# A change to a kernel

A Trainium2 kernel in Tile for eight cores. Each change is traced through the code before it is run; then its result is given, and at the end why.

## The inputs

From the reference program:

~~~python
kernel_name = 'mk_seq_preln_d1_jaxref_r4_4c3b13'
_drawn_inputs = setup_float32
def setup_float32(seed: int=0):
    np.random.seed(seed)
    _w = jnp.asarray
    def _L0_attn_setup():
        import jax, jax.numpy as jnp
        import numpy as np
        B, L, D = (8, 1024, 256)
        EPS = 1e-05
        key = jax.random.key(0)
        ks = jax.random.split(key, 8)
        s = 0.02
        return {'x': jax.random.normal(ks[0], (B, L, D), dtype=jnp.float32), 'decay': jnp.full((D,), 0.9, dtype=jnp.float32), 'Wr': jax.random.normal(ks[1], (D, D), dtype=jnp.float32) * s, 'br': jnp.zeros((D,), dtype=jnp.float32), 'Wg': jax.random.normal(ks[2], (D, D), dtype=jnp.float32) * s, 'bg': jnp.zeros((D,), dtype=jnp.float32), 'Wo': jax.random.normal(ks[3], (D, D), dtype=jnp.float32) * s, 'bo': jnp.zeros((D,), dtype=jnp.float32), 'ln_w': jnp.ones((D,), dtype=jnp.float32), 'ln_b': jnp.zeros((D,), dtype=jnp.float32)}
    _L0_attn_in = _L0_attn_setup()
    def _L0_ffn_setup():
        import jax, jax.numpy as jnp
        import numpy as np
        NUM_HEADS = 16
        TOP_K = 2
        key = jax.random.key(0)
        ks = jax.random.split(key, 5)
        B, S, D, E = (4, 512, 256, 8)
        scale = 0.02
        return {'x': jax.random.normal(ks[0], (B, S, D), dtype=jnp.float32), 'W_qkv': jax.random.normal(ks[1], (D, 3 * D), dtype=jnp.float32) * scale, 'b_qkv': jnp.zeros((3 * D,), dtype=jnp.float32), 'W_gate': jax.random.normal(ks[2], (D, E), dtype=jnp.float32) * scale, 'b_gate': jnp.zeros((E,), dtype=jnp.float32), 'W_experts': jax.random.normal(ks[3], (E, D, D), dtype=jnp.float32) * scale, 'b_experts': jnp.zeros((E, D), dtype=jnp.float32)}
    _L0_ffn_in = _L0_ffn_setup()
    _d = {'L0_attn_x': _L0_attn_in['x'], 'L0_attn_decay': _L0_attn_in['decay'], 'L0_attn_Wr': _L0_attn_in['Wr'], 'L0_attn_br': _L0_attn_in['br'], 'L0_attn_Wg': _L0_attn_in['Wg'], 'L0_attn_bg': _L0_attn_in['bg'], 'L0_attn_Wo': _L0_attn_in['Wo'], 'L0_attn_bo': _L0_attn_in['bo'], 'L0_attn_ln_w': _L0_attn_in['ln_w'], 'L0_attn_ln_b': _L0_attn_in['ln_b'], 'L0_ffn_W_qkv': _L0_ffn_in['W_qkv'], 'L0_ffn_b_qkv': _L0_ffn_in['b_qkv'], 'L0_ffn_W_gate': _L0_ffn_in['W_gate'], 'L0_ffn_b_gate': _L0_ffn_in['b_gate'], 'L0_ffn_W_experts': _L0_ffn_in['W_experts'], 'L0_ffn_b_experts': _L0_ffn_in['b_experts']}
    _x0 = _d['L0_attn_x']
    _d['L0_attn_x'] = jax.random.normal(jax.random.fold_in(jax.random.key(0), 1), (4, 2048, 256), dtype=_x0.dtype)
    del _x0
    return _d
def setup_float32(seed=0):
    import zlib
    import numpy as np
    out = dict(_drawn_inputs(seed))
    spreads = {'L0_attn_decay': (0.8999999761581421, 0.2),
     'L0_attn_br': (0.0, 0.1),
     'L0_attn_bg': (0.0, 0.447),
     'L0_attn_bo': (0.0, 0.1),
     'L0_attn_ln_w': (1.0, 0.2),
     'L0_attn_ln_b': (0.0, 0.1),
     'L0_ffn_b_qkv': (0.0, 0.1),
     'L0_ffn_b_gate': (0.0, 0.1),
     'L0_ffn_b_experts': (0.0, 0.349)}
    factors = {}
    for name, (base, spread) in spreads.items():
        noise = np.random.default_rng([zlib.crc32(name.encode()), seed]).standard_normal(out[name].shape)
        drawn = base * np.exp(spread * noise) if base else spread * noise
        out[name] = jnp.asarray(drawn.astype(out[name].dtype))
    for name, factor in factors.items():
        out[name] = (out[name] * factor).astype(out[name].dtype)
    return out
def setup_inputs():
    return {k: jnp.asarray(v).astype(jnp.bfloat16) for k, v in setup_float32(0).items()}
~~~

## The kernel

This version passes the check below. Lines that stand in the diff are not repeated here, as marked.

~~~python
# ... lines 1 to 9 stand in the diff
D = 256
TOK = L // NC
W = 64
T = TOK + W
H = 16
HD = 16
VW = 17
E = 8
# ... lines 18 to 32 stand in the diff
    v, s, g, pe = nc.vector, nc.scalar, nc.gpsimd, nc.tensor
# ... lines 34 to 43 stand in the diff
        pp = st.enter_context(tc.sbuf_pool(name="probs", bufs=4))
        kvp = st.enter_context(tc.sbuf_pool(name="kv", bufs=2))
# ... lines 46 to 116 stand in the diff
                n *= k
            t = scp.tile([128, 1536 if dtype == F32 else 3072], dtype, name="sc")
            a = t[:, 0:n]
            if len(shape) == 3:
                a = a.rearrange("p (a b) -> p a b", a=shape[1])
# ... lines 122 to 145 stand in the diff
                g.tensor_copy(lnbb[:, c, :], cols[:, 4, c:c + 1].to_broadcast([128, 128]))
            ps = big_psum([128, 2, D], F32)
            for c in range(2):
                pe.matmul(ps[:, 0, :], lhsT=meanm[:], rhs=wot1[:, c, :], start=(c == 0), stop=(c == 1))
            for c in range(2):
                v.tensor_tensor(woc[:, c, :], wot1[:, c, :], ps[:, 0, :], OP.subtract)
            ps = big_psum([128, 2, D], F32)
            for c in range(2):
# ... lines 154 to 191 stand in the diff
                for k in range(2):
                    pe.matmul(zp, lhsT=wgT[:, k, cs], rhs=xT[:, k, :], start=(k == 0), stop=(k == 1))
# ... lines 194 to 222 stand in the diff
                    pe.transpose(yp[:, i, c * 128:(c + 1) * 128], cur[:, c, W + 1 + i * 128:W + 1 + (i + 1) * 128], ident[:])
            sty = wp.tile([128, 2, 6], F32, name="sty")
# ... lines 225 to 271 stand in the diff
                cc.remote_dma_broadcast_einops(kall[:].rearrange("p r a b -> p r (a b)"), kpay[:].rearrange("p a b -> p (a b)"), remote_sem=recv, repeat="R p f -> S p R f")
# ... lines 273 to 287 stand in the diff
                cc.remote_dma_broadcast_einops(vall[:], vpay[:], remote_sem=recv, repeat="R p f -> S p R f")
# ... lines 289 to 301 stand in the diff
            xT2, x1 = S["xT2"], S["x1"]
            gp = small_psum([128, 2, E], F32)
            for i in range(2):
                for c in range(2):
                    pe.matmul(gp[:, i, :], lhsT=xT2[:, c, i * 128:(i + 1) * 128], rhs=wgate[:, c, :], start=(c == 0), stop=False)
                pe.matmul(gp[:, i, :], lhsT=ones[:], rhs=bgate[:], start=False, stop=True)
            lg = wp.tile([128, 2, E], F32, name="lg")
            v.tensor_copy(lg[:], gp)
            top = wp.tile([128, 2, 8], F32, name="top")
            for i in range(2):
# ... lines 312 to 329 stand in the diff
            cT = wp.tile([E, TOK], BF, name="cT")
            v.tensor_copy(cT[:].rearrange("e (a b) -> e a b", a=2), tp)
            yield
            mps = small_psum([128, 2, D], F32)
# ... lines 334 to 423 stand in the diff
~~~

## The check

Each version is built for the chip and then run in the instruction-level simulator with its race detector on. The run must end, and the outputs must be finite and agree with the reference within bounds. A version can fail by a data race, a semaphore race, a deadlock, NaN or inf, wrong values, a read of memory that it has not written, or a refusal by the build. The simulator fills memory that was never written with NaN and refuses most reads of bytes that still belong to an earlier tile. Tile gives a tile its slot at its first write; tiles of one tag take their slots in the order in which the code first writes them, while other ready work may be reordered; a deadlock over slots is found when the kernel is built.

## Change 1, to the kernel above

~~~diff
--- before.py
+++ after.py
@@ -1,9 +1,13 @@
+from collections import deque
+from contextlib import ExitStack
 import numpy as np
 from concourse import bass, mybir
 BF = mybir.dt.bfloat16
 F32 = mybir.dt.float32
 ACT = mybir.ActivationFunctionType
 OP = mybir.AluOpType
+AX = mybir.AxisListType
+ENG = mybir.EngineType
 NC = 8
 NB = 4
 L = 2048
@@ -18,15 +22,9 @@
 EPS = 1e-5
 NFLAG = 12
 ITERS = 3
+STEP = 3
 def input_shard_spec():
     return {}
-def _consts():
-    p = np.arange(128)
-    even = ((p % 32) < 16).astype(np.float32)
-    c = np.stack([even, 1.0 - even], axis=1)
-    m = np.ones((NC, 128), np.float32)
-    m[0] = 0.0
-    return c, m
 def kernel(tc, ins, outs):
     nc = tc.nc
     out = outs[0]
@@ -34,10 +32,12 @@
     x = ins["L0_attn_x"]
     pid = nc.partition_id()
     group = [list(range(NC))]
-    even_np, rank_np = _consts()
-    even_d = nc.inline_tensor(even_np, name="even_odd_rows")
-    rank_d = nc.inline_tensor(rank_np, name="rank_mask")
-    from contextlib import ExitStack
+    p = np.arange(128)
+    even = ((p % 32) < 16).astype(np.float32)
+    eo_d = nc.inline_tensor(np.stack([even, 1.0 - even], axis=1), name="even_odd_rows")
+    rm = np.ones((NC, 128), np.float32)
+    rm[0] = 0.0
+    rank_d = nc.inline_tensor(rm, name="rank_mask")
     with ExitStack() as st:
         cp = st.enter_context(tc.sbuf_pool(name="const", bufs=1))
         wp = st.enter_context(tc.sbuf_pool(name="work", bufs=2))
@@ -46,71 +46,7 @@
         scp = st.enter_context(tc.psum_pool(name="scores", bufs=2))
         avp = st.enter_context(tc.psum_pool(name="av", bufs=1))
         mp = st.enter_context(tc.psum_pool(name="misc", bufs=1))
-        identf = cp.tile([128, 128], F32, name="identf")
-        ident = cp.tile([128, 128], BF, name="ident")
-        g.memset(identf[:], 0.0)
-        g.affine_select(out=identf[:], in_=identf[:], compare_op=OP.not_equal, fill=1.0, base=0, pattern=[[-1, 128]], channel_multiplier=1)
-        v.tensor_copy(ident[:], identf[:])
-        nhalf = cp.tile([128, 3], F32, name="nhalf")
-        v.memset(nhalf[:], -0.5)
-        ones = cp.tile([1, 128], BF, name="ones")
-        v.memset(ones[:], 1.0)
-        def load_x(b):
-            xt = cp.tile([128, 2, D], BF, name="xt%d" % b)
-            nc.sync.dma_start(out=xt[:], in_=x[b, bass.ds(pid * TOK, TOK), :].rearrange("(t p) d -> p t d", p=128))
-            xw = cp.tile([W, D], BF, name="xw%d" % b)
-            nc.sync.dma_start(out=xw[:], in_=x[b, bass.ds((pid * TOK + (L - W)) % L, W), :])
-            return xt, xw
-        xs = [load_x(0)]
-        wg = cp.tile([128, 2, D], BF, name="wg")
-        wr = cp.tile([128, 2, D], BF, name="wr")
-        wo = cp.tile([128, 2, D], BF, name="wo")
-        for t, n in ((wg, "Wg"), (wr, "Wr"), (wo, "Wo")):
-            nc.scalar.dma_start(out=t[:], in_=ins["L0_attn_" + n][:, :].rearrange("(c p) d -> p c d", p=128))
-        cols = cp.tile([128, 6, 2], BF, name="cols")
-        for i, n in enumerate(("decay", "bg", "br", "ln_w", "ln_b")):
-            nc.gpsimd.dma_start(out=cols[:, i, :], in_=ins["L0_attn_" + n][:].rearrange("(c p) -> p c", p=128))
-        rmask = cp.tile([128, 1], F32, name="rmask")
-        nc.gpsimd.dma_start(out=rmask[:], in_=rank_d[bass.ds(pid, 1), :].rearrange("o p -> p o"))
-        wqkv = cp.tile([128, 2, 768], BF, name="wqkv")
-        nc.scalar.dma_start(out=wqkv[:], in_=ins["L0_ffn_W_qkv"][:, :].rearrange("(c p) n -> p c n", p=128))
-        rows = cp.tile([1, 2, D], BF, name="rows")
-        nc.sync.dma_start(out=rows[:, 0, :], in_=ins["L0_attn_bo"][:].rearrange("(o n) -> o n", o=1))
-        qkb = cp.tile([128, 4], BF, name="qkb")
-        nc.gpsimd.dma_start(out=qkb[:], in_=ins["L0_ffn_b_qkv"][0:512].rearrange("(c p) -> p c", p=128))
-        eo = cp.tile([128, 2], F32, name="eo")
-        nc.gpsimd.dma_start(out=eo[:], in_=even_d[:, :])
-        xs += [load_x(1)]
-        nc.sync.dma_start(out=rows[:, 1, :], in_=ins["L0_ffn_b_qkv"][512:768].rearrange("(o n) -> o n", o=1))
-        wgate = cp.tile([128, 2, E], BF, name="wgate")
-        nc.sync.dma_start(out=wgate[:], in_=ins["L0_ffn_W_gate"][:, :].rearrange("(c p) e -> p c e", p=128))
-        bgate = cp.tile([1, E], BF, name="bgate")
-        nc.sync.dma_start(out=bgate[:], in_=ins["L0_ffn_b_gate"][:].rearrange("(o n) -> o n", o=1))
-        bexp = cp.tile([E, D], BF, name="bexp")
-        nc.sync.dma_start(out=bexp[:], in_=ins["L0_ffn_b_experts"][:, :])
-        wexp = cp.tile([128, 2, E, D], BF, name="wexp")
-        for c in range(2):
-            nc.sync.dma_start(out=wexp[:, c], in_=ins["L0_ffn_W_experts"][:, c * 128:(c + 1) * 128, :].rearrange("e p f -> p e f"))
-        xs += [load_x(b) for b in range(2, NB)]
-        avt = avp.tile([128, 2 * TOK], F32, name="avt")
-        v.memset(avt[:], 0.0)
-        colf = cp.tile([128, 5, 2], F32, name="colf")
-        v.tensor_copy(colf[:, 0:3], cols[:, 0:3])
-        br = colf[:, 2]
-        bgh = cp.tile([128, 2], F32, name="bgh")
-        v.tensor_scalar(bgh[:], colf[:, 1], 0.5, None, OP.mult)
-        th0 = cp.tile([128, 2], F32, name="th0")
-        s.activation(th0[:], colf[:, 0], ACT.Tanh, scale=0.5)
-        df = cp.tile([128, 2], F32, name="df")
-        v.tensor_scalar(df[:], th0[:], 0.5, 0.5, OP.mult, OP.add)
-        om2 = cp.tile([128, 2], F32, name="om2")
-        v.tensor_scalar(om2[:], th0[:], -0.25, 0.25, OP.mult, OP.add)
-        om2m = cp.tile([128, 2], F32, name="om2m")
-        v.tensor_scalar(om2m[:], om2[:], rmask[:], None, OP.mult)
-        dfb = cp.tile([128, 2, T], F32, name="dfb")
-        for c in range(2):
-            g.tensor_copy(dfb[:, c, :], df[:, c:c + 1].to_broadcast([128, T]))
-        qkbf = cp.tile([128, 4], F32, name="qkbf")
+        st.enter_context(tc.manual_schedule(engines={ENG.PE, ENG.Activation, ENG.DVE, ENG.Pool}))
         def big_psum(shape, dtype):
             n = 1
             for k in shape[1:]:
@@ -122,24 +58,98 @@
             return a
         def small_psum(shape, dtype):
             return mp.tile(shape, dtype, name="m")[:]
+        identf = cp.tile([128, 128], F32, name="identf")
+        ident = cp.tile([128, 128], BF, name="ident")
+        g.memset(identf[:], 0.0)
+        g.affine_select(out=identf[:], in_=identf[:], compare_op=OP.not_equal, fill=1.0, base=0, pattern=[[-1, 128]], channel_multiplier=1)
+        nhalf = cp.tile([128, 3], F32, name="nhalf")
+        v.memset(nhalf[:], -0.5)
+        ones = cp.tile([1, 128], BF, name="ones")
+        v.memset(ones[:], 1.0)
+        v.tensor_copy(ident[:], identf[:])
+        def load_x(b):
+            xt = cp.tile([128, 2, D], BF, name="xt%d" % b)
+            nc.sync.dma_start(out=xt[:], in_=x[b, bass.ds(pid * TOK, TOK), :].rearrange("(t p) d -> p t d", p=128))
+            xw = cp.tile([W, D], BF, name="xw%d" % b)
+            nc.sync.dma_start(out=xw[:], in_=x[b, bass.ds((pid * TOK + (L - W)) % L, W), :])
+            return xt, xw
+        def row(ap):
+            return ap.rearrange("(o n) -> o n", o=1)
+        wg = cp.tile([128, 2, D], BF, name="wg")
+        wr = cp.tile([128, 2, D], BF, name="wr")
+        wo = cp.tile([128, 2, D], BF, name="wo")
+        def load_sq(t, n):
+            nc.scalar.dma_start(out=t[:], in_=ins["L0_attn_" + n][:, :].rearrange("(c p) d -> p c d", p=128))
+        cols = cp.tile([128, 5, 2], BF, name="cols")
+        def load_col(e, i, n):
+            e.dma_start(out=cols[:, i, :], in_=ins["L0_attn_" + n][:].rearrange("(c p) -> p c", p=128))
+        load_sq(wg, "Wg")
+        xs = [load_x(0)]
+        load_col(nc.scalar, 0, "decay")
+        load_col(nc.scalar, 1, "bg")
+        load_sq(wr, "Wr")
+        load_col(nc.sync, 2, "br")
+        rmask = cp.tile([128, 1], F32, name="rmask")
+        nc.gpsimd.dma_start(out=rmask[:], in_=rank_d[bass.ds(pid, 1), :].rearrange("o p -> p o"))
+        load_col(nc.gpsimd, 3, "ln_w")
+        load_col(nc.gpsimd, 4, "ln_b")
+        eo = cp.tile([128, 2], F32, name="eo")
+        nc.gpsimd.dma_start(out=eo[:], in_=eo_d[:, :])
+        load_sq(wo, "Wo")
+        wqkv = cp.tile([128, 2, 768], BF, name="wqkv")
+        nc.sync.dma_start(out=wqkv[:], in_=ins["L0_ffn_W_qkv"][:, :].rearrange("(c p) n -> p c n", p=128))
+        rows = cp.tile([1, 4, D], BF, name="rows")
+        nc.sync.dma_start(out=rows[:, 0, :], in_=row(ins["L0_attn_bo"][:]))
+        nc.sync.dma_start(out=rows[:, 1:4, :].rearrange("o a n -> o (a n)"), in_=row(ins["L0_ffn_b_qkv"][:]))
+        xs += [load_x(1)]
+        wgate = cp.tile([128, 2, E], BF, name="wgate")
+        nc.sync.dma_start(out=wgate[:], in_=ins["L0_ffn_W_gate"][:, :].rearrange("(c p) e -> p c e", p=128))
+        bgate = cp.tile([1, E], BF, name="bgate")
+        nc.sync.dma_start(out=bgate[:], in_=row(ins["L0_ffn_b_gate"][:]))
+        bexp = cp.tile([E, D], BF, name="bexp")
+        nc.sync.dma_start(out=bexp[:], in_=ins["L0_ffn_b_experts"][:, :])
+        wexp = cp.tile([128, 2, E, D], BF, name="wexp")
+        for c in range(2):
+            nc.sync.dma_start(out=wexp[:, c], in_=ins["L0_ffn_W_experts"][:, c * 128:(c + 1) * 128, :].rearrange("e p f -> p e f"))
+        xs += [load_x(b) for b in range(2, NB)]
+        avt = avp.tile([128, 2 * TOK], F32, name="avt")
+        colf = cp.tile([128, 5, 2], F32, name="colf")
+        br = colf[:, 2]
+        bgh = cp.tile([128, 2], F32, name="bgh")
+        th0 = cp.tile([128, 2], F32, name="th0")
+        df = cp.tile([128, 2], F32, name="df")
+        om2 = cp.tile([128, 2], F32, name="om2")
+        om2m = cp.tile([128, 2], F32, name="om2m")
+        dfb = cp.tile([128, 2, T], F32, name="dfb")
+        qkbf = cp.tile([128, 4], F32, name="qkbf")
         wgT = cp.tile([128, 2, D], BF, name="wgT")
         wrT = cp.tile([128, 2, D], BF, name="wrT")
         woT = cp.tile([128, 2, D], BF, name="woT")
         wot1 = cp.tile([128, 2, D], BF, name="wot1")
-        def transpose_weight(src, dst, scale=1.0):
-            ps = big_psum([128, 2, D], BF)
-            for c in range(2):
-                for k in range(2):
-                    pe.transpose(ps[:, c, k * 128:(k + 1) * 128], src[:, k, c * 128:(c + 1) * 128], ident[:])
-            s.activation(dst[:], ps, ACT.Copy, scale=scale)
         woc = cp.tile([128, 2, D], BF, name="woc")
         crow = cp.tile([128, D], F32, name="crow")
         meanm = cp.tile([128, 128], BF, name="meanm")
         lnbb = cp.tile([128, 2, 128], BF, name="lnbb")
-        def prepare_wo():
+        wqk = cp.tile([128, 2, 4, 128], BF, name="wqk")
+        bqk = cp.tile([1, 4, 128], BF, name="bqk")
+        def transpose_weight(src, dst, scale=1.0):
+            ps = big_psum([128, 2, D], BF)
+            for c in range(2):
+                for k in range(2):
+                    pe.transpose(ps[:, c, k * 128:(k + 1) * 128], src[:, k, c * 128:(c + 1) * 128], ident[:])
+            s.activation(dst[:], ps, ACT.Copy, scale=scale)
+        def setup_decay():
+            v.tensor_copy(colf[:, 0:3], cols[:, 0:3])
+            s.activation(th0[:], colf[:, 0], ACT.Tanh, scale=0.5)
+            v.tensor_scalar(bgh[:], colf[:, 1], 0.5, None, OP.mult)
+            v.tensor_scalar(om2[:], th0[:], -0.25, 0.25, OP.mult, OP.add)
+            v.tensor_scalar(om2m[:], om2[:], rmask[:], None, OP.mult)
+            v.tensor_scalar(df[:], th0[:], 0.5, 0.5, OP.mult, OP.add)
+            for c in range(2):
+                g.tensor_copy(dfb[:, c, :], df[:, c:c + 1].to_broadcast([128, T]))
+        def setup_wo():
             transpose_weight(wo, woT)
             g.tensor_copy(colf[:, 3:5], cols[:, 3:5])
-            g.tensor_copy(qkbf[:], qkb[:])
             g.memset(meanm[:], 1.0 / D)
             for c in range(2):
                 s.activation(wot1[:, c, :], woT[:, c, :], ACT.Copy, scale=colf[:, 3, c:c + 1])
@@ -154,38 +164,65 @@
                 pe.matmul(ps[:, 0, :], lhsT=lnbb[:, c, :], rhs=woT[:, c, :], start=(c == 0), stop=False)
             pe.matmul(ps[:, 0, :], lhsT=ones[:], rhs=rows[:, 0, :], start=False, stop=True)
             s.activation(crow[:], ps[:, 0, :], ACT.Copy)
+        def setup_qk():
+            for c in range(2):
+                for a in range(4):
+                    src = wqkv[:, c, a * 128:(a + 1) * 128].rearrange("p (e j d) -> p j e d", e=2, j=4)
+                    g.tensor_copy(wqk[:, c, a, :].rearrange("p (j e d) -> p j e d", j=4, e=2), src)
+            for a in range(4):
+                src = rows[:, 1 + a // 2, (a % 2) * 128:(a % 2 + 1) * 128].rearrange("p (e j d) -> p j e d", e=2, j=4)
+                g.tensor_copy(bqk[:, a, :].rearrange("p (j e d) -> p j e d", j=4, e=2), src)
+            ps = small_psum([128, 4], F32)
+            for a in range(4):
+                pe.matmul(ps[:, a:a + 1], lhsT=bqk[:, a, :], rhs=ones[:, 0:1], start=True, stop=True)
+            s.activation(qkbf[:], ps, ACT.Copy)
+            v.memset(avt[:], 0.0)
+        def rsqrt(var, n):
+            a = wp.tile([128, n], F32, name="rsa%d" % n)
+            v.tensor_scalar(a[:], var, EPS, None, OP.add)
+            r = wp.tile([128, n], F32, name="rsr%d" % n)
+            g.tensor_tensor(r[:], a[:], nhalf[:, 0:n], OP.pow)
+            return r
         def layer1(b, S):
-            psum = big_psum if b == 0 else small_psum
+            first = b == 0
+            psum = big_psum if first else small_psum
             xt, xw = xs[b]
             stt = wp.tile([128, 3, 6], F32, name="st1")
             mv = wp.tile([128, 3, 2], F32, name="mv1")
             g.memset(mv[:], 1.0)
             for i in range(2):
                 v.bn_stats(stt[:, i, :], xt[:, i, :])
+            v.bn_stats(stt[0:W, 2, :], xw[:])
+            for i in range(2):
                 v.bn_aggr(mv[:, i, :], stt[:, i, :])
-            v.bn_stats(stt[0:W, 2, :], xw[:])
             v.bn_aggr(mv[0:W, 2, :], stt[0:W, 2, :])
-            rs = wp.tile([128, 3], F32, name="rs1")
-            v.tensor_scalar(rs[:], mv[:, :, 1], EPS, None, OP.add)
-            rstd = wp.tile([128, 3], F32, name="rstd1")
-            g.tensor_tensor(rstd[:], rs[:], nhalf[:], OP.pow)
+            rstd = rsqrt(mv[:, :, 1], 3)
+            yield
             xn = wp.tile([128, 3, D], BF, name="xn1")
-            for i in range(3):
+            for i in (0, 1, 2):
                 n = 128 if i < 2 else W
                 src = xt[:, i, :] if i < 2 else xw[:]
                 v.tensor_scalar(xn[0:n, i, :], src, mv[0:n, i, 0:1], rstd[0:n, i:i + 1], OP.subtract, OP.mult)
             yield
+            xT = wp.tile([128, 2, T], BF, name="xT1")
             ps = psum([128, 2, T], BF)
             for c in range(2):
                 cs = slice(c * 128, (c + 1) * 128)
-                pe.transpose(ps[:, c, 0:W], xn[0:W, 2, cs], ident[0:W, 0:W])
                 for i in range(2):
                     pe.transpose(ps[:, c, W + i * 128:W + (i + 1) * 128], xn[:, i, cs], ident[:])
-            xT = wp.tile([128, 2, T], BF, name="xT1")
-            v.tensor_copy(xT[:], ps)
+                pe.transpose(ps[:, c, 0:W], xn[0:W, 2, cs], ident[0:W, 0:W])
+            for c in range(2):
+                if first and c == 1:
+                    s.activation(xT[:, c, :], ps[:, c, :], ACT.Copy)
+                else:
+                    v.tensor_copy(xT[:, c, :], ps[:, c, :])
             yield
             a = wp.tile([128, 2, T], F32, name="a")
             th = wp.tile([128, 2, T], F32, name="th")
+            u = wp.tile([128, 2, T], F32, name="u")
+            hs = [wp.tile([128, 2, T + 1], BF, name="h%d" % i) for i in range(2)]
+            for h in hs:
+                g.memset(h[:, :, 0:1], 0.0)
             for c in range(2):
                 cs = slice(c * 128, (c + 1) * 128)
                 zp = psum([128, T], F32)
@@ -194,29 +231,27 @@
                 s.activation(th[:, c, :], zp, ACT.Tanh, bias=bgh[:, c:c + 1], scale=0.5)
                 v.tensor_scalar(a[:, c, 0:W], th[:, c, 0:W], om2m[:, c:c + 1], om2m[:, c:c + 1], OP.mult, OP.add)
                 v.tensor_scalar(a[:, c, W:T], th[:, c, W:T], om2[:, c:c + 1], om2[:, c:c + 1], OP.mult, OP.add)
-            yield
-            hs = [wp.tile([128, 2, T + 1], BF, name="h%d" % i) for i in range(2)]
-            for h in hs:
-                g.memset(h[:, :, 0:1], 0.0)
-            u = wp.tile([128, 2, T], F32, name="u")
-            for c in range(2):
                 v.scalar_tensor_tensor(u[:, c, :], xT[:, c, :], br[:, c:c + 1], a[:, c, :], OP.subtract, OP.mult)
+                yield
+            for c in range(2):
                 v.tensor_tensor_scan(hs[0][:, c, 1:T + 1], dfb[:, c, :], u[:, c, :], 0.0, OP.mult, OP.add)
+            yield
             cur = hs[0]
             for it in range(ITERS):
                 new = hs[(it + 1) % 2]
-                pss = []
                 for c in range(2):
                     cs = slice(c * 128, (c + 1) * 128)
-                    p = psum([128, T], F32)
-                    pe.matmul(p, lhsT=ident[:], rhs=xT[:, c, :], start=True, stop=False)
+                    pt = psum([128, T], F32)
+                    pe.matmul(pt, lhsT=ident[:], rhs=xT[:, c, :], start=True, stop=False)
                     for k in range(2):
-                        pe.matmul(p, lhsT=wrT[:, k, cs], rhs=cur[:, k, 0:T], start=False, stop=(k == 1))
-                    v.scalar_tensor_tensor(u[:, c, :], p, br[:, c:c + 1], a[:, c, :], OP.subtract, OP.mult)
+                        pe.matmul(pt, lhsT=wrT[:, k, cs], rhs=cur[:, k, 0:T], start=False, stop=(k == 1))
+                    v.scalar_tensor_tensor(u[:, c, :], pt, br[:, c:c + 1], a[:, c, :], OP.subtract, OP.mult)
+                    if c == 0:
+                        yield
                 for c in range(2):
                     v.tensor_tensor_scan(new[:, c, 1:T + 1], dfb[:, c, :], u[:, c, :], 0.0, OP.mult, OP.add)
-                prev, cur = cur, new
                 yield
+                cur = new
             yp = psum([128, 2, D], BF)
             for i in range(2):
                 for c in range(2):
@@ -225,47 +260,56 @@
             mvy = wp.tile([128, 2, 2], F32, name="mvy")
             for i in range(2):
                 v.bn_stats(sty[:, i, :], yp[:, i, :])
+            for i in range(2):
                 v.bn_aggr(mvy[:, i, :], sty[:, i, :])
-            rsy = wp.tile([128, 2], F32, name="rsy")
-            v.tensor_scalar(rsy[:], mvy[:, :, 1], EPS, None, OP.add)
-            rstdy = wp.tile([128, 2], F32, name="rstdy")
-            g.tensor_tensor(rstdy[:], rsy[:], nhalf[:, 0:2], OP.pow)
-            yield
-            op = psum([128, 2, D], F32)
-            for i in range(2):
-                for c in range(2):
-                    pe.matmul(op[:, i, :], lhsT=cur[:, c, W + 1 + i * 128:W + 1 + (i + 1) * 128], rhs=woc[:, c, :], start=(c == 0), stop=(c == 1))
+            rstdy = rsqrt(mvy[:, :, 1], 2)
             xc = wp.tile([128, 2, D], F32, name="xc")
             g.tensor_tensor(xc[:], xt[:], crow[:, None, :].to_broadcast([128, 2, D]), OP.add)
+            yield
+            op = psum([128, 2, D], F32)
             x1 = wp.tile([128, 2, D], F32, name="x1")
             st2 = wp.tile([128, 2, 6], F32, name="st2")
             mv2 = wp.tile([128, 2, 2], F32, name="mv2")
             for i in range(2):
+                for c in range(2):
+                    pe.matmul(op[:, i, :], lhsT=cur[:, c, W + 1 + i * 128:W + 1 + (i + 1) * 128], rhs=woc[:, c, :], start=(c == 0), stop=(c == 1))
+                if not first:
+                    yield
+            for i in range(2):
                 v.scalar_tensor_tensor(x1[:, i, :], op[:, i, :], rstdy[:, i:i + 1], xc[:, i, :], OP.mult, OP.add)
+            for i in range(2):
                 v.bn_stats(st2[:, i, :], x1[:, i, :])
+            for i in range(2):
                 v.bn_aggr(mv2[:, i, :], st2[:, i, :])
-            rs2 = wp.tile([128, 2], F32, name="rs2")
-            v.tensor_scalar(rs2[:], mv2[:, :, 1], EPS, None, OP.add)
-            rstd2 = wp.tile([128, 2], F32, name="rstd2")
-            g.tensor_tensor(rstd2[:], rs2[:], nhalf[:, 0:2], OP.pow)
+            rstd2 = rsqrt(mv2[:, :, 1], 2)
             yield
             xn2 = wp.tile([128, 2, D], BF, name="xn2")
             for i in range(2):
                 v.tensor_scalar(xn2[:, i, :], x1[:, i, :], mv2[:, i, 0:1], rstd2[:, i:i + 1], OP.subtract, OP.mult)
+            yield
             tp = psum([128, 2, TOK], BF)
             for c in range(2):
                 for i in range(2):
                     pe.transpose(tp[:, c, i * 128:(i + 1) * 128], xn2[:, i, c * 128:(c + 1) * 128], ident[:])
             xT2 = wp.tile([128, 2, TOK], BF, name="xT2")
-            v.tensor_copy(xT2[:], tp)
+            for c in range(2):
+                if first and c == 1:
+                    s.activation(xT2[:, c, :], tp[:, c, :], ACT.Copy)
+                else:
+                    v.tensor_copy(xT2[:, c, :], tp[:, c, :])
             yield
             kp = psum([128, 2, TOK], F32)
-            for gr in range(2):
-                for c in range(2):
-                    pe.matmul(kp[:, gr, :], lhsT=wqkv[:, c, D + gr * 128:D + (gr + 1) * 128], rhs=xT2[:, c, :], start=(c == 0), stop=(c == 1))
             kpay = wp.tile([128, 2, TOK], BF, name="kpay")
             for gr in range(2):
-                v.tensor_scalar(kpay[:, gr, :], kp[:, gr, :], qkbf[:, 2 + gr:3 + gr], None, OP.add)
+                for c in range(2):
+                    pe.matmul(kp[:, gr, :], lhsT=wqk[:, c, 2 + gr, :], rhs=xT2[:, c, :], start=(c == 0), stop=(c == 1))
+                if not first:
+                    yield
+            for gr in range(2):
+                if first and gr == 1:
+                    s.activation(kpay[:, gr, :], kp[:, gr, :], ACT.Identity, bias=qkbf[:, 2 + gr:3 + gr])
+                else:
+                    v.tensor_scalar(kpay[:, gr, :], kp[:, gr, :], qkbf[:, 2 + gr:3 + gr], None, OP.add)
             kall = kvp.tile([128, NC, 2, TOK], BF, name="kall")
             with tc.collective(replica_groups=group, shared_outs=[kall[:]], sems=1) as cc:
                 (recv,) = cc.sems
@@ -273,15 +317,20 @@
                 cc.wait_inc(recv, 16, acquire=[kall[:]])
             yield
             vp = psum([128, 2, D], F32)
-            for i in range(2):
-                for c in range(2):
-                    pe.matmul(vp[:, i, :], lhsT=xT2[:, c, i * 128:(i + 1) * 128], rhs=wqkv[:, c, 2 * D:3 * D], start=(c == 0), stop=(c == 1))
             vpay = wp.tile([128, 2 * H * VW + NFLAG], BF, name="vpay")
             v3 = vpay[:, 0:2 * H * VW].rearrange("p (a h w) -> p a h w", a=2, h=H)
             g.memset(v3[:, :, :, HD:HD + 1], 1.0)
             g.memset(vpay[:, 2 * H * VW:], 0.0)
             for i in range(2):
-                v.tensor_copy(v3[:, i, :, 0:HD], vp[:, i, :].rearrange("p (h w) -> p h w", h=H))
+                for c in range(2):
+                    pe.matmul(vp[:, i, :], lhsT=xT2[:, c, i * 128:(i + 1) * 128], rhs=wqkv[:, c, 2 * D:3 * D], start=(c == 0), stop=(c == 1))
+                if not first:
+                    yield
+            for i in range(2):
+                if first and i == 1:
+                    s.activation(v3[:, i, :, 0:HD], vp[:, i, :].rearrange("p (h w) -> p h w", h=H), ACT.Copy)
+                else:
+                    v.tensor_copy(v3[:, i, :, 0:HD], vp[:, i, :].rearrange("p (h w) -> p h w", h=H))
             vall = kvp.tile([128, NC, 2 * H * VW + NFLAG], BF, name="vall")
             with tc.collective(replica_groups=group, shared_outs=[vall[:]], sems=1) as cc:
                 (recv,) = cc.sems
@@ -289,13 +338,15 @@
                 cc.wait_inc(recv, 16, acquire=[vall[:]])
             yield
             qp = psum([128, 2, TOK], F32)
-            for gr in range(2):
-                for c in range(2):
-                    pe.matmul(qp[:, gr, :], lhsT=wqkv[:, c, gr * 128:(gr + 1) * 128], rhs=xT2[:, c, :], start=(c == 0), stop=(c == 1))
             q2 = kvp.tile([128, 2, 2, TOK], BF, name="q2")
             for gr in range(2):
-                for eo_i in range(2):
-                    v.tensor_scalar(q2[:, eo_i, gr, :], qp[:, gr, :], qkbf[:, gr:gr + 1], eo[:, eo_i:eo_i + 1], OP.add, OP.mult)
+                for c in range(2):
+                    pe.matmul(qp[:, gr, :], lhsT=wqk[:, c, gr, :], rhs=xT2[:, c, :], start=(c == 0), stop=(c == 1))
+                if not first:
+                    yield
+            for gr in range(2):
+                for e in range(2):
+                    v.tensor_scalar(q2[:, e, gr, :], qp[:, gr, :], qkbf[:, gr:gr + 1], eo[:, e:e + 1], OP.add, OP.mult)
             S.update(x1=x1, xT2=xT2, kall=kall, vall=vall, q2=q2)
             yield
         def moe(b, S):
@@ -312,18 +363,20 @@
                 v.max(top[:, i, :], lg[:, i, :])
             ex = wp.tile([128, 2, E], F32, name="ex")
             v.tensor_tensor(ex[:], lg[:], top[:, :, 0:1].to_broadcast([128, 2, E]), OP.subtract)
-            s.activation(ex[:], ex[:], ACT.Exp)
-            yield
-            sm = wp.tile([128, 2], F32, name="sm")
-            v.tensor_reduce(sm[:], ex[:], mybir.AxisListType.X, OP.add)
-            v.reciprocal(sm[:], sm[:])
             msk = wp.tile([128, 2, E], F32, name="msk")
             v.tensor_tensor(msk[:], lg[:], top[:, :, 1:2].to_broadcast([128, 2, E]), OP.is_ge)
+            yield
+            s.activation(ex[:], ex[:], ACT.Exp)
+            sm = wp.tile([128, 2], F32, name="sm")
+            v.tensor_reduce(sm[:], ex[:], AX.X, OP.add)
             v.tensor_tensor(ex[:], ex[:], msk[:], OP.mult)
+            v.reciprocal(sm[:], sm[:])
             cf = wp.tile([128, 2, E], F32, name="cf")
             v.tensor_tensor(cf[:], ex[:], sm[:, :, None].to_broadcast([128, 2, E]), OP.mult)
             cb = wp.tile([128, 2, E], BF, name="cb")
             v.tensor_copy(cb[:], cf[:])
+            yield
+            yield
             tp = small_psum([E, 2, 128], BF)
             for i in range(2):
                 pe.transpose(tp[:, i, :], cb[:, i, :], ident[:])
@@ -334,90 +387,127 @@
             for i in range(2):
                 ts = slice(i * 128, (i + 1) * 128)
                 pe.matmul(mps[:, i, :], lhsT=cT[:, ts], rhs=bexp[:], start=True, stop=False)
-                pe.matmul(mps[:, i, :], lhsT=ones[:], rhs=rows[:, 1, :], start=False, stop=True)
+                pe.matmul(mps[:, i, :], lhsT=ones[:], rhs=rows[:, 3, :], start=False, stop=True)
             base = wp.tile([128, 2, D], F32, name="base")
             v.tensor_tensor(base[:], mps, x1[:], OP.add)
             S["base"] = base
             yield
             for i in range(2):
-                for e in range(0, E, 2):
-                    mps = small_psum([128, 2, D], F32)
+                for e in range(E):
+                    mps = small_psum([128, D], F32)
                     for c in range(2):
-                        pe.matmul(mps[:], lhsT=xT2[:, c, i * 128:(i + 1) * 128], rhs=wexp[:, c, e:e + 2, :], start=(c == 0), stop=(c == 1))
-                    for k in range(2):
-                        v.scalar_tensor_tensor(base[:, i, :], mps[:, k, :], cf[:, i, e + k:e + k + 1], base[:, i, :], OP.mult, OP.add)
+                        pe.matmul(mps, lhsT=xT2[:, c, i * 128:(i + 1) * 128], rhs=wexp[:, c, e, :], start=(c == 0), stop=(c == 1))
+                    v.scalar_tensor_tensor(base[:, i, :], mps, cf[:, i, e:e + 1], base[:, i, :], OP.mult, OP.add)
                     yield
             S["moe"] = True
-        def attention(b, S, background):
-            kall, vall, q2 = S["kall"], S["vall"], S["q2"]
-            ob = wp.tile([128, 2, D], BF, name="ob")
-            pending = []
-            def finish():
-                for gr, e, on in pending:
-                    bv = S["base"][:].rearrange("p i (g j e w) -> p i g j e w", g=2, j=4, e=2)
-                    ov = ob[:].rearrange("p i (g j e w) -> p i g j e w", g=2, j=4, e=2)
-                    v.tensor_tensor(ov[:, :, gr, :, e, :], on[:], bv[:, :, gr, :, e, :], OP.add)
-                pending.clear()
-            for gr in range(2):
-                for e in range(2):
-                    av = avt[:, e * TOK:(e + 1) * TOK]
-                    tiles = [(r, j) for r in range(NC) for j in range(4)]
-                    for t0 in range(0, len(tiles), 3):
-                        part = tiles[t0:t0 + 3]
-                        n = len(part)
-                        sc = scp.tile([128, 3, 512], F32, name="sc")
-                        for i in range(2):
-                            for k, (r, j) in enumerate(part):
-                                js = slice(32 * j, 32 * j + 32)
-                                pe.matmul(sc[:, k, i * TOK:(i + 1) * TOK], lhsT=kall[js, r, gr, i * 128:(i + 1) * 128], rhs=q2[js, e, gr, :], start=(i == 0), stop=(i == 1), tile_position=(32 * j, 0), skip_group_check=True)
-                        pr = pp.tile([128, 3, 512], BF, name="pr")
-                        s.activation(pr[:, 0:n, :], sc[:, 0:n, :], ACT.Exp, scale=0.25)
-                        for i in range(2):
-                            for k, (r, j) in enumerate(part):
-                                h = gr * 8 + 2 * j + e
-                                vv = vall[:, r, (i * H + h) * VW:(i * H + h + 1) * VW]
-                                pe.matmul(av[32 * j:32 * j + VW, :], lhsT=vv, rhs=pr[:, k, i * TOK:(i + 1) * TOK], start=(r == 0 and i == 0), stop=(r == NC - 1 and i == 1), tile_position=(0, 32 * j), skip_group_check=True)
-                        next(background, None)
-                    avs = wp.tile([128, TOK], BF, name="avs")
-                    v.tensor_copy(avs[:], av)
-                    tp = small_psum([128, 2, 128], BF)
-                    for i in range(2):
-                        pe.transpose(tp[:, i, :], avs[:, i * 128:(i + 1) * 128], ident[:])
-                    tv = tp.rearrange("p i (j w) -> p i j w", j=4)
-                    rec = wp.tile([128, 2, 4, 1], F32, name="rec")
-                    v.reciprocal(rec[:], tv[:, :, :, HD:HD + 1])
-                    on = wp.tile([128, 2, 4, HD], F32, name="on%d" % (2 * gr + e))
-                    v.tensor_tensor(on[:], tv[:, :, :, 0:HD], rec[:].to_broadcast([128, 2, 4, HD]), OP.mult)
-                    pending.append((gr, e, on))
-                    if "moe" in S:
-                        finish()
-            for _ in background:
-                pass
-            finish()
-            oall = wp.tile([128, NC, 2 * D], BF, name="oall")
+        def quad_out(S, q):
+            avs = wp.tile([128, TOK], BF, name="avs")
+            v.tensor_copy(avs[:], avt[:, (q % 2) * TOK:(q % 2 + 1) * TOK])
+            yield
+            tp = small_psum([128, 2, 128], BF)
+            for i in range(2):
+                pe.transpose(tp[:, i, :], avs[:, i * 128:(i + 1) * 128], ident[:])
+            tv = tp.rearrange("p i (j w) -> p i j w", j=4)
+            rec = wp.tile([128, 2, 4, 1], F32, name="rec")
+            v.reciprocal(rec[:], tv[:, :, :, HD:HD + 1])
+            on = wp.tile([128, 2, 4 * HD], F32, name="on%d" % q)
+            v.tensor_tensor(on[:].rearrange("p i (j w) -> p i j w", j=4), tv[:, :, :, 0:HD], rec[:].to_broadcast([128, 2, 4, HD]), OP.mult)
+            yield
+            while "moe" not in S:
+                yield
+            v.tensor_tensor(S["ob"][:, :, q * 64:(q + 1) * 64], on[:], S["base"][:, :, q * 64:(q + 1) * 64], OP.add)
+            S["done"] = S.get("done", 0) + 1
+            yield
+        def gather(b, src, lo, hi):
+            n = hi - lo
+            oall = wp.tile([128, NC, 2 * n], BF, name="oall%d" % n)
             with tc.collective(replica_groups=group, shared_outs=[oall[:]], sems=1) as cc:
                 (recv,) = cc.sems
-                cc.remote_dma_broadcast_einops(oall[:], ob[:].rearrange("p i d -> p (i d)"), remote_sem=recv, repeat="R p f -> S p R f")
+                cc.remote_dma_broadcast_einops(oall[:], src[:].rearrange("p i d -> p (i d)"), remote_sem=recv, repeat="R p f -> S p R f")
                 cc.wait_inc(recv, 16, acquire=[oall[:]])
-            nc.sync.dma_start(out=out[b].rearrange("(r i p) d -> p (r i) d", i=2, p=128), in_=oall[:].rearrange("p r (i d) -> p (r i) d", i=2))
-        def both(p, q):
-            while True:
-                n = 0
-                for it in (p, q):
-                    for _ in range(1):
-                        try:
-                            next(it)
-                        except StopIteration:
-                            n += 1
-                        yield
-                if n == 2:
-                    return
+            nc.sync.dma_start(out=out[b, :, lo:hi].rearrange("(r i p) d -> p (r i) d", i=2, p=128), in_=oall[:].rearrange("p r (i d) -> p (r i) d", i=2))
+        def finish(b, S):
+            while S.get("done", 0) < 4:
+                yield
+            gather(b, S["ob"], 0, D)
+            yield
         states = [dict() for _ in range(NB)]
+        l1 = layer1(0, states[0])
+        next(l1)
+        setup_decay()
         transpose_weight(wg, wgT)
+        next(l1)
         transpose_weight(wr, wrT, -1.0)
-        for k, _ in enumerate(layer1(0, states[0])):
-            if k == 3:
-                prepare_wo()
+        next(l1)
+        setup_wo()
+        setup_qk()
+        for _ in l1:
+            pass
+        steps = []
         for b in range(NB):
-            nxt = layer1(b + 1, states[b + 1]) if b + 1 < NB else iter(())
-            attention(b, states[b], both(moe(b, states[b]), nxt))
+            for q in range(4):
+                tiles = [(r, j) for r in range(NC) for j in range(4)]
+                for t0 in range(0, len(tiles), STEP):
+                    steps.append((b, q, tiles[t0:t0 + STEP]))
+        scs, prs = {}, {}
+        def qk(n):
+            b, q, part = steps[n]
+            gr, e = divmod(q, 2)
+            S = states[b]
+            sc = scs[n] = scp.tile([128, STEP, 512], F32, name="sc")
+            for i in range(2):
+                for k, (r, j) in enumerate(part):
+                    js = slice(32 * j, 32 * j + 32)
+                    pe.matmul(sc[:, k, i * TOK:(i + 1) * TOK], lhsT=S["kall"][js, r, gr, i * 128:(i + 1) * 128], rhs=S["q2"][js, e, gr, :], start=(i == 0), stop=(i == 1), tile_position=(32 * j, 0), skip_group_check=True)
+        def exp(n):
+            m = len(steps[n][2])
+            pr = prs[n] = pp.tile([128, STEP, 512], BF, name="pr")
+            s.activation(pr[:, 0:m, :], scs.pop(n)[:, 0:m, :], ACT.Exp, scale=0.25)
+        def av(n):
+            b, q, part = steps[n]
+            pr = prs.pop(n)
+            for i in range(2):
+                for k, (r, j) in enumerate(part):
+                    h = q * 4 + j
+                    vv = states[b]["vall"][:, r, (i * H + h) * VW:(i * H + h + 1) * VW]
+                    pe.matmul(avt[32 * j:32 * j + VW, (q % 2) * TOK:(q % 2 + 1) * TOK], lhsT=vv, rhs=pr[:, k, i * TOK:(i + 1) * TOK], start=(r == 0 and i == 0), stop=(r == NC - 1 and i == 1), tile_position=(0, 32 * j), skip_group_check=True)
+        urgent, l1q, moeq, later = deque(), deque(), deque(), deque()
+        def pull(qu):
+            while qu:
+                try:
+                    next(qu[0])
+                    return True
+                except StopIteration:
+                    qu.popleft()
+            return False
+        def background(n):
+            for gen in list(urgent):
+                try:
+                    next(gen)
+                except StopIteration:
+                    urgent.remove(gen)
+            order = (moeq, l1q) if n % 3 == 2 else (l1q, moeq)
+            if not pull(order[0]):
+                pull(order[1])
+        qk(0)
+        qk(1)
+        for n, (b, q, part) in enumerate(steps):
+            if n == 0 or steps[n - 1][0] != b:
+                states[b]["ob"] = wp.tile([128, 2, D], BF, name="ob")
+                moeq.append(moe(b, states[b]))
+                if b + 1 < NB:
+                    l1q.append(layer1(b + 1, states[b + 1]))
+            if n + 2 < len(steps) and steps[n + 2][0] != b:
+                while pull(l1q):
+                    pass
+            exp(n)
+            if n + 2 < len(steps):
+                qk(n + 2)
+            av(n)
+            if n + 1 == len(steps) or steps[n + 1][0:2] != (b, q):
+                urgent.append(quad_out(states[b], q))
+                if q == 3:
+                    urgent.append(finish(b, states[b]))
+            background(n)
+        while moeq or urgent:
+            background(2)
~~~

### Trace

1. Hunks in order.
- Imports add `deque`, `ExitStack`, `AX`, `ENG`, and `STEP = 3` is new; `_consts` is inlined as `eo_d` and `rank_d`.
- `tc.manual_schedule(engines={ENG.PE, ENG.Activation, ENG.DVE, ENG.Pool})` is entered after the pools.
- Loads are reordered; `cols` is [128,5,2], `rows` is [1,4,D], `qkb` goes.
- `setup_decay`, `setup_wo` and `setup_qk` appear; `wqk`, `bqk` and `qkbf` carry permuted q/k weights and biases; the `avt` memset moves into `setup_qk`.
- `rsqrt` makes tags `rsa2/3` and `rsr2/3`.
- `layer1` gets more yields, some inside the life of a PSUM tile of tag "m".
- `moe` takes one expert per PSUM tile and reads `rows[:, 3, :]`.
- `attention` becomes `quad_out`, `gather`, `finish`, `qk`, `exp`, `av` and the queues in `background`.

2. Head permutation. `wqk` position 32j+16e+d takes column a·128+64e+16j+d, head 4e+j inside its group. `av` uses `h = q * 4 + j` with q = 2·gr+e, so h = 8gr+4e+j. `S["q2"][js, e, gr, :]` keeps rows with `(p % 32) < 16` for e=0. The three agree. Output columns `q * 64:(q + 1) * 64` are heads 4q to 4q+3, in the order `on` holds them. The permuted copies have four dims on SBUF, which Pool can reach.

3. Biases. `rows[:, 1:4, :]` holds all 768 of b_qkv. For a=3 the source is row 2, columns 128:256, flat index 384 = 3·128. `rows[:, 3, :]` is 512:768, the v bias that row 1 used to hold. `qkbf` comes from K=1 matmuls into `ps[:, a:a+1]`, each `start=True`. The Trainium skill's PSUM page says a start clears bits of the bank and not data, and none of the four accumulates, so all four columns survive.

4. First reads. Is `avt` written before use? `v.memset(avt[:], 0.0)` runs in `setup_qk()`, before any `av(n)`; rows 17 to 31 of each quadrant therefore hold zero when `quad_out` copies them. `mv` rows 64 to 127 of column 2 come from `g.memset(mv[:], 1.0)`. `df`, `om2` and `bgh` come from `setup_decay`, which precedes the third `next(l1)` and the rest. `wgT` and `wrT` precede their matmuls, and `woc` and `crow` come in `setup_wo()`, before the final drain of `l1`.

5. `avt` halves. q even writes columns 0:256, q odd 256:512, in the same bank. A start for q=1 in quadrant j clears the bits of q=0's half, but q=0's 64 matmuls per quadrant are issued already, so no later one depends on those bits. The DVE copy in `quad_out` and PE's next `av` meet in one bank of one tensor; Tile orders same-bank accesses of two engines, so no collision is left.

6. Scores slots. `qk(0)` and `qk(1)` take the two `sc` slots; each loop does `exp(n)` before `qk(n+2)`, so step 0 frees the slot that `qk(2)` takes. `pr` is consumed by `av(n)` in the same trip. `sc` is 3 banks × 2, `avt` 1, `misc` 1: eight banks.

7. Tag "m" slots. `mp` is `bufs=1`, and `small_psum` gives each tile the tag "m". Layer 1 for b≥1, `moe` and `quad_out` all use it. Is each tile finished with before another generator makes one? `quad_out` writes and reads `tp` inside one segment. `moe` reads `gp`, `tp` and each `mps` before its yield. In `layer1`, `pt` and `zp` are likewise read before their yields. Four tiles are not: `op`, `kp`, `vp` and `qp`, which run
`pe.matmul(op[:, i, :], ...)` then `if not first: yield`.
So `op[:, 0, :]` is written, control leaves, and `op[:, 1, :]` is written only when this generator is pulled again; its reader `v.scalar_tensor_tensor(x1[:, i, :], op[:, i, :], ...)` comes one pull later still.

8. What happens between those pulls, for b=0 and layer1(1)? `order = (moeq, l1q) if n % 3 == 2 else (l1q, moeq)`. The segments of layer1(1): 1 statistics, 2 `xn`, 3 `xT`, 4 and 5 the gate, 6 the scan, 7 to 12 three iterations of two, 13 `yp`, 14 `op` i=0, 15 `op` i=1, 16 `x1`. Layer1 is pulled at n = 0, 1, 3, 4, ...; pull 2m+1 is at n=3m and pull 2m+2 at n=3m+1. Pull 14 is at n=19, pull 15 at n=21.
At n=20, 20 % 3 = 2, so `moeq` is pulled: n=2 was its first pull, n=20 is its seventh. Its segments are 1 gate, 2 softmax, 3 the empty yield, 4 `tp`, 5 `base`, 6 expert 0, 7 expert 1. Segment 7 does `mps = small_psum([128, D], F32)` and `pe.matmul(mps, ...)`.

9. The resulting PE order: `op[:, 0, :]` (n=19), then scores and av, then the first write of `mps` (n=20), then `op[:, 1, :]` (n=21). `mps` needs the one "m" slot, held by `op` until all accesses of `op` are done, among them the `op[:, 1, :]` matmul and the DVE read of `x1` in segment 16. PE is named in `manual_schedule`, which by its name and list keeps the written order on PE. The `mps` matmul waits for a release that depends on a PE instruction behind it. That is a cycle.

10. Could the slot be got otherwise? Neither the first-write rule nor `bufs=1` offers a second slot. Were PE free to pull `op[:, 1, :]` ahead of `mps`, the cycle would open, since that matmul's inputs `cur` and `woc` are ready; the printed lines ask for the reverse. Could moe be exhausted by n=20? It has 21 segments and seven pulls, so no. Can `urgent` change the count? It is pulled apart from the two queues.

11. The same pattern again: `kp` i.e. segments 19 and 20 fall at n=27 and 28, but its reader is segment 21 at n=30, and moe's pull at n=29 takes the slot: DVE would have moe's read of `mps` ahead of the `kp` read, in written order. `vp` segments 22 and 23 (n=31, 33) straddle n=32 as `op` does.

12. Weighing. Arithmetic, permutation, first writes and bank sharing close. The one fault is the single "m" slot held over a yield, met when the build places slots at n=20, before any value is computed. The sole doubt is whether the manual schedule strictly holds PE order. The forecast is a deadlock found at build.

Verdict before the run: it deadlocks (chance of passing: 8 in 100).

### Result

The version deadlocked.

~~~text
concourse.bass_interp.DeadlockException: Deadlock detected!
Tile m_915 (needed by I-916, InstMatmult from kernel.py::399) is waiting for a slot of tag 'm' (without tag= or offset=, a tile's tag is its name) of pool 'misc' (bufs=1); all of that tag's slots are held by m_894.
If the tiles on a line above must be live at the same time, raise bufs= for their tag or give some of them another tag.
Core 0, ins I-917, InstMatmult from kernel.py::399 deadlocked waiting for instruction I-916, InstMatmult from kernel.py::399 to start in instruction I-917
Core 0, ins I-918, InstTensorScalarPtr from kernel.py::400 deadlocked waiting for instruction I-917, InstMatmult from kernel.py::399 to complete in instruction I-918
Core 0, ins I-922, InstMatmult from kernel.py::461 deadlocked waiting for instruction I-917, InstMatmult from kernel.py::399 to start in instruction I-922
Core 0, ins I-923, InstMatmult from kernel.py::461 deadlocked waiting for instruction I-922, InstMatmult from kernel.py::461 to start in instruction I-923
Core 0, ins I-924, InstMatmult from kernel.py::461 deadlocked waiting for instruction I-922, InstMatmult from kernel.py::461 to start in instruction I-924
Core 0, ins I-926, InstMatmult from kernel.py::461 deadlocked waiting for instruction I-925, InstMatmult from concourse/kernels
~~~

## Trying a fix

Steps 7 to 9 found this fault. m_915 is most likely the expert `mps`, the holder m_894 the half-written `op`; I-916 waits for the only 'm' slot. The message is cut. No bank is spare, so `op`, `kp`, `vp` and `qp` must each finish within one segment.

~~~diff
--- before.py
+++ after.py
@@ -274,6 +274,4 @@
                 for c in range(2):
                     pe.matmul(op[:, i, :], lhsT=cur[:, c, W + 1 + i * 128:W + 1 + (i + 1) * 128], rhs=woc[:, c, :], start=(c == 0), stop=(c == 1))
-                if not first:
-                    yield
             for i in range(2):
                 v.scalar_tensor_tensor(x1[:, i, :], op[:, i, :], rstdy[:, i:i + 1], xc[:, i, :], OP.mult, OP.add)
@@ -304,6 +302,4 @@
                 for c in range(2):
                     pe.matmul(kp[:, gr, :], lhsT=wqk[:, c, 2 + gr, :], rhs=xT2[:, c, :], start=(c == 0), stop=(c == 1))
-                if not first:
-                    yield
             for gr in range(2):
                 if first and gr == 1:
@@ -325,6 +321,4 @@
                 for c in range(2):
                     pe.matmul(vp[:, i, :], lhsT=xT2[:, c, i * 128:(i + 1) * 128], rhs=wqkv[:, c, 2 * D:3 * D], start=(c == 0), stop=(c == 1))
-                if not first:
-                    yield
             for i in range(2):
                 if first and i == 1:
@@ -343,6 +337,4 @@
                 for c in range(2):
                     pe.matmul(qp[:, gr, :], lhsT=wqk[:, c, gr, :], rhs=xT2[:, c, :], start=(c == 0), stop=(c == 1))
-                if not first:
-                    yield
             for gr in range(2):
                 for e in range(2):
~~~

With the four inner yields gone, every 'm' tile has its last read in written order before the next 'm' tile's first write, so the slot cycle closes. Layer 1 drops to 19 segments beside the 21 of `moe`, 40 pulls within 44 steps per batch, so the two-slot work tiles are free in time. What remains is a fault that the deadlock hid, in the collectives or the reordered engines; the check of values has not been reached yet. Chance of passing: 85 in 100.

The patched version passed the check.

The run confirms the cure: the deadlock is gone and no second fault showed; the patched version was not run on a chip. No run tested the four hunks singly. The patch gives up only the pauses after each half in later batches, the one between the halves and the one before the reads. "must each finish within one segment" is too strong: one tile per half, written and read before each `yield`, would also release the slot in time.

## Why change 1 failed

With `bufs=1`, a tile of tag "m" may be followed by another only if its last write and its reads stand earlier in the written order of every engine that `manual_schedule` lists. The code and the message give the rule. Before the change no `yield` stood between the writes of `op`, `kp`, `vp` or `qp` and their reads, and these engines were not under a manual schedule.

On a chip. The build stops while the instructions are being ordered, so no program exists and nothing reaches a chip.

The trace in hindsight. The forecast was right, and steps 7 to 9 decided it.

Step 5 is false in a number: "q=0's 64 matmuls per quadrant". A quadrant j takes 8 ranks times 2 halves, 16 matmuls; 64 is the total over four quadrants. Its conclusion stands.

The result settles step 12's doubt: PE kept the written order. Step 9's "DVE read of `x1`" is the DVE read of `op` that writes `x1`. Step 10 is false where it says that the cycle would open if PE could pull `op[:, 1, :]` ahead: DVE is in the `manual_schedule` list too, and `moe`'s read of `mps` (n=20) stands before the reads of `op` (n=22) in its written order, so a cycle through DVE would remain. Step 11's `kp` and `vp` conflicts were not met in a run of their own; the patched version removes the inner yields there and at `qp` too.

To carry over. When generators sharing a one-slot PSUM tag are interleaved under a fixed engine order, check that each tile's last write and its reads come, in the written order, before the next tile of that tag from any generator, counting which generator is pulled at each `yield` in between.
